# A change to a kernel

A Trainium2 kernel in Tile for eight cores. Each change is traced through the code before it is run; then its result is given, and at the end why.

## The inputs

From the reference program:

~~~python
kernel_name = 'mk_adaln_ffn_d2_seqx_r4_cb9d26'
~~~

The reference program's inputs, by name, type and shape, before any split over the cores:

~~~text
x: bfloat16 [4, 512, 256]
cond_8: bfloat16 [4, 8]
L0_cond_weight: bfloat16 [8, 256, 256]
L0_cond_mask: bfloat16 [256, 256]
L0_cond_bias: bfloat16 [256]
L0_ffn_router_w: bfloat16 [8, 256]
L0_ffn_expert_weights: bfloat16 [8, 256, 256]
L1_cond_W_base: bfloat16 [256, 256]
L1_cond_b_base: bfloat16 [256]
L1_cond_As: bfloat16 [8, 16, 256]
L1_cond_Bs: bfloat16 [8, 256, 16]
L1_ffn_gate_w: bfloat16 [256, 8]
L1_ffn_exp_gate: bfloat16 [8, 256, 352]
L1_ffn_exp_up: bfloat16 [8, 256, 352]
L1_ffn_exp_down: bfloat16 [8, 352, 256]
L1_ffn_sh_gate: bfloat16 [2, 256, 352]
L1_ffn_sh_up: bfloat16 [2, 256, 352]
L1_ffn_sh_down: bfloat16 [2, 352, 256]
~~~

## The kernel

This version passes the check below.

~~~python
from contextlib import ExitStack
from concourse import bass, mybir
from concourse.libnrt import (
    PhysicalAddress,
    get_dma_mask_from_physical,
    logical_to_physical_core_id,
)
BF = mybir.dt.bfloat16
F32 = mybir.dt.float32
ACT = mybir.ActivationFunctionType
OP = mybir.AluOpType
AX = mybir.AxisListType
CORES = [list(range(8))]
T = 256
D = 256
E = 8
F = 352
SENDS = (((0, 128, 0, 256),), ((0, 128, 0, 128), (0, 128, 128, 80), (0, 48, 208, 48), (48, 80, 208, 48)))
STORES = (((0, 128, 1),), ((0, 48, 3), (48, 80, 4)))
FCH = ((0, 128), (128, 128), (256, 96))
SLOTS = 128
WIDE = (0, 128, F - 128)
def input_shard_spec():
    return {
        "x": (("core_a", "core_b"), "hbm", None),
        "L0_cond_weight": (None, ("core_a", "core_b", "hbm"), None),
        "L0_cond_mask": (("core_a", "core_b", "hbm"), None),
    }
def kernel(tc, ins, outs):
    nc = tc.nc
    out = outs[0]
    out_rows = out[:, :, :].flatten_outer_dims().rearrange("(r c p) d -> p r c d", r=8, p=128)
    PE, DVE, ACTE, SP = (mybir.EngineType.PE, mybir.EngineType.DVE, mybir.EngineType.Activation, mybir.EngineType.SP)
    POOL = mybir.EngineType.Pool
    with (
        tc.sbuf_pool(name="const", bufs=1) as cp,
        tc.sbuf_pool(name="wts", bufs=1) as wp,
        tc.sbuf_pool(name="work", bufs=1) as sb,
        tc.sbuf_pool(name="rot", bufs=6) as rot,
        tc.psum_pool(name="ps", bufs=7) as ps,
        tc.psum_pool(name="ps1", bufs=1) as ps1,
        tc.tile_pool(name="dram", bufs=1, space=bass.MemoryType.DRAM) as dp,
    ):
        with tc.manual_schedule(engines={PE, DVE, ACTE, SP, POOL}):
            fins, gath = _compute(tc, ins, cp, wp, sb, rot, ps, ps1, dp)
        with tc.collective(replica_groups=CORES, shared_outs=[b[:] for b in gath], sems=sum(len(x) for x in SENDS)) as cc:
            n = 0
            for c, sends in enumerate(SENDS):
                for arm in tc.SwitchCoreId([POOL, SP, ACTE], n=256):
                    rank = arm.logical % 8
                    if rank == 0 and c == 0:
                        cc.wait_entry_barrier(synchronizes=[b[:] for b in gath])
                    if rank == 0:
                        nc.scalar.dma_start(out=out_rows[:, 0, c], in_=fins[c][:])
                        done = 0
                        for k, (p0, pn, need) in enumerate(STORES[c]):
                            rows = slice(p0, p0 + pn)
                            for m in range(done, need):
                                q0, qn, d0, dn = sends[m]
                                cc.wait_inc(
                                    cc.sems[n + m], 7 * 8, acquire=[gath[c][q0 : q0 + qn, :, d0 : d0 + dn]]
                                )
                            done = need
                            (nc.scalar if k % 2 else nc.sync).dma_start(out=out_rows[rows, 1:8, c], in_=gath[c][rows])
                        continue
                    me = arm.pa.phys
                    dst = logical_to_physical_core_id(arm.logical - rank, arm.node_id_4)
                    mask_ = get_dma_mask_from_physical(me, dst)
                    engines = [e for e in range(16) if mask_ >> e & 1][:8]
                    pa = PhysicalAddress.from_phys(dst, node_id=arm.node_id_4)
                    for m, (p0, pn, d0, dn) in enumerate(sends):
                        cc.remote_dma(
                            gath[c][p0 : p0 + pn, rank - 1, d0 : d0 + dn],
                            fins[c][p0 : p0 + pn, d0 : d0 + dn],
                            remote_sem=cc.sems[n + m],
                            pid=pa.pnc,
                            routing_id=pa.rid,
                            dma_engine_mask=sum(1 << e for e in engines),
                        )
                n += len(sends)
def _compute(tc, ins, cp, wp, sb, rot, ps, ps1, dp):
    PE, DVE, ACTE = (mybir.EngineType.PE, mybir.EngineType.DVE, mybir.EngineType.Activation)
    nc = tc.nc
    v, a, t, g = nc.vector, nc.scalar, nc.tensor, nc.gpsimd
    warm = cp.tile([128, D], BF, name="warm")
    v.memset(warm[:], 1.0)
    ones = warm[:, 0:128]
    ident = cp.tile([128, 128], BF, name="ident")
    g.affine_select(
        out=ident[:], in_=ones, pattern=[[-1, 128]], compare_op=OP.is_equal, fill=0.0, base=0, channel_multiplier=1
    )
    rows = cp.tile([128, D], BF, name="rows")
    v.memset(rows[:], 0.0)
    g.dma_start(out=rows[E : E + 1], in_=ins["L0_cond_bias"].rearrange("(a p) -> a p", a=1))
    g.dma_start(out=rows[0:E], in_=ins["L0_ffn_router_w"][:, :])
    wball = [cp.tile([128, 8, 32], BF, name=f"wball{tt}") for tt in range(2)]
    exchange = ExitStack()
    cc = exchange.enter_context(tc.collective(replica_groups=CORES, shared_outs=[b[:] for b in wball], sems=2))
    yall = cp.tile([128, 4, E], BF, name="yall")
    nc.sync.dma_start(out=yall[:], in_=ins["cond_8"][:, :].unsqueeze(0).to_broadcast([128, 4, E]))
    wsl = cp.tile([128, 2, D], BF, name="wsl")
    a.dma_start(out=wsl[:], in_=ins["L0_cond_weight"].rearrange("e (o h) t -> (e o) h t", h=2))
    mask = cp.tile([32, D], BF, name="mask")
    nc.sync.dma_start(out=mask[:], in_=ins["L0_cond_mask"][:, :])
    xn = cp.tile([128, 2, D], BF, name="xn")
    a.dma_start(out=xn[:], in_=ins["x"][0].rearrange("(c p) d -> p c d", p=128))
    Bs = cp.tile([128, 2, E, 16], BF, name="Bs")
    we = wp.tile([128, 2, E, D], BF, name="we")
    def load_expert(h, c):
        nc.sync.dma_start(
            out=we[:, c, 2 * h : 2 * h + 2],
            in_=ins["L0_ffn_expert_weights"][2 * h : 2 * h + 2, c * 128 : c * 128 + 128, :].rearrange("e p o -> p e o"),
        )
    for h, c in ((0, 0), (1, 0), (2, 0), (0, 1)):
        load_expert(h, c)
    a.preload_act_table(ACT.Exp)
    idle = ps.tile([128, D], F32, name="big")
    def keep_warm(n):
        for _ in range(n):
            t.matmul(idle[:], lhsT=ones, rhs=warm[:], start=True, stop=True)
    keep_warm(11)
    by_row = ident[:].rearrange("p (e o) -> p o e", e=E)
    rsel = cp.tile([128, 16], F32, name="rsel")
    v.tensor_reduce(out=rsel[:], in_=by_row, axis=AX.X, op=OP.add)
    esel = cp.tile([128, E], F32, name="esel")
    v.tensor_reduce(out=esel[:], in_=ident[:].rearrange("p (e o) -> p e o", e=E), axis=AX.X, op=OP.add)
    ysel = cp.tile([128, 4, E], F32, name="ysel")
    v.tensor_tensor(out=ysel[:], in0=yall[:], in1=esel[:].unsqueeze(1).to_broadcast([128, 4, E]), op=OP.mult)
    ycol = cp.tile([128, 4], F32, name="ycol")
    v.tensor_reduce(out=ycol[:], in_=ysel[:], axis=AX.X, op=OP.add)
    yrep = cp.tile([128, 4, 16], BF, name="yrep")
    v.tensor_tensor(
        out=yrep[:], in0=rsel[:].unsqueeze(1).to_broadcast([128, 4, 16]),
        in1=ycol[:].unsqueeze(2).to_broadcast([128, 4, 16]), op=OP.mult,
    )
    pw = [ps.tile([128, 4, 16, 2], F32, name="big") for tt in range(2)]
    def weighted_rows(tt):
        for h in range(2):
            t.matmul(
                pw[tt][:, :, :, h], lhsT=wsl[:, h, tt * 128 : tt * 128 + 128], rhs=yrep[:], start=True, stop=True
            )
    tpm = ps1.tile([128, 2, 32], BF, name="tp")
    for tt in range(2):
        t.transpose(tpm[:, tt], mask[:, tt * 128 : tt * 128 + 128], ident[0:32, 0:32])
    maskT = cp.tile([128, 2, 32], BF, name="maskT")
    v.tensor_copy(maskT[:], tpm[:])
    weighted_rows(0)
    weighted_rows(1)
    keep_warm(1)
    send = [cp.tile([128, 4, 2, 32], BF, name=f"send{tt}") for tt in range(2)]
    for tt in range(2):
        v.tensor_tensor(
            out=send[tt][:],
            in0=pw[tt][:].rearrange("p b o h -> p b (o h)").unsqueeze(2).to_broadcast([128, 4, 2, 32]),
            in1=maskT[:, tt].unsqueeze(1).unsqueeze(1).to_broadcast([128, 4, 2, 32]),
            op=OP.mult,
        )
    a.copy(we[0:1, 1, 2, 0:1], send[0][0:1, 0, 0, 0:1])
    idx = cp.tile([128, 128, E], BF, name="idx")
    g.tensor_copy(idx[:], ident[:].unsqueeze(2).to_broadcast([128, 128, E]))
    w1 = cp.tile([128, 2, 128], BF, name="w1")
    g.memset(w1[:], 0.0)
    ybc = cp.tile([128, E], BF, name="ybc")
    pid = g.partition_id()
    g.dma_start(out=ybc[:], in_=ins["cond_8"][bass.ds(pid // 2, 1), :].to_broadcast([128, E]))
    for tt in range(2):
        inc = cc.remote_dma_broadcast_einops(
            wball[tt][:], send[tt][:].rearrange("p b k f -> p (b k) f"), remote_sem=cc.sems[tt],
            rearrange="R p S f -> S p R f",
        )
    for tt in range(2):
        cc.wait_inc(cc.sems[tt], inc, acquire=[wball[tt][:]])
    exchange.close()
    for h, c in ((1, 1), (2, 1), (3, 0), (3, 1)):
        load_expert(h, c)
    for o in range(2):
        nc.sync.dma_start(out=Bs[:, o], in_=ins["L1_cond_Bs"][:, o * 128 : o * 128 + 128, :].rearrange("e p r -> p e r"))
    wbase = cp.tile([128, 2, D], BF, name="wbase")
    nc.sync.dma_start(out=wbase[:], in_=ins["L1_cond_W_base"].rearrange("(c p) t -> p c t", p=128))
    As = cp.tile([128, D], BF, name="As")
    nc.sync.dma_start(out=As[:], in_=ins["L1_cond_As"].rearrange("e r c -> (e r) c"))
    sgu = [[wp.tile([128, 2, F], BF, name=f"sgu{k}{i}") for i in range(2)] for k in range(2)]
    rgu = [wp.tile([128, 2, E, F], BF, name=f"rgu{k}") for k in range(2)]
    for i in range(2):
        for k, key in enumerate(("gate", "up")):
            nc.sync.dma_start(out=sgu[k][i][:], in_=ins["L1_ffn_sh_" + key][i].rearrange("(c p) f -> p c f", p=128))
    for e in range(E):
        for k, key in enumerate(("gate", "up")):
            nc.sync.dma_start(
                out=rgu[k][:, :, e], in_=ins["L1_ffn_exp_" + key][e].rearrange("(c p) f -> p c f", p=128)
            )
    sdn = [wp.tile([128, 3, D], BF, name=f"sdn{i}") for i in range(2)]
    for i in range(2):
        src = ins["L1_ffn_sh_down"][i]
        nc.sync.dma_start(out=sdn[i][:, 0:2], in_=src[0:256].rearrange("(c p) d -> p c d", p=128))
        nc.sync.dma_start(out=sdn[i][0:96, 2], in_=src[256:F])
    rdn = wp.tile([128, E, 3, D], BF, name="rdn")
    w1d = dp.tile([2 * E, T], BF, name="w1d")
    wbc = sb.tile([128, 2 * E, T], BF, name="wbc")
    def load_down(e):
        nc.sync.dma_start(out=rdn[:, e, 0:2], in_=ins["L1_ffn_exp_down"][e, 0:256].rearrange("(c p) d -> p c d", p=128))
        nc.sync.dma_start(out=rdn[32:128, e, 2], in_=ins["L1_ffn_exp_down"][e, 256:F])
    for e in range(4):
        load_down(e)
    rows1 = cp.tile([128, D], BF, name="rows1")
    v.memset(rows1[:], 0.0)
    g.dma_start(out=rows1[0:1], in_=ins["L1_cond_b_base"].rearrange("(a p) -> a p", a=1))
    gw = cp.tile([128, 2, E], BF, name="gw")
    g.dma_start(out=gw[:], in_=ins["L1_ffn_gate_w"].rearrange("(c p) e -> p c e", p=128))
    rwT = sb.tile([128, 2, E], BF, name="rwT")
    b1T = sb.tile([128, 2, 1], BF, name="b1T")
    xT = sb.tile([128, 2, T], BF, name="xT")
    tpx = ps.tile([128, 2, T], BF, name="big")
    for d in range(2):
        for c in range(2):
            t.transpose(tpx[:, d, c * 128 : c * 128 + 128], xn[:, c, d * 128 : d * 128 + 128], ident[:])
    a.copy(xT[:], tpx[:])
    keep_warm(2)
    px = [ps.tile([128, 2, 128], F32, name="big") for c in range(2)]
    for c in range(2):
        for o in range(2):
            t.matmul(
                px[c][:, o], lhsT=xn[:, c, o * 128 : o * 128 + 128], rhs=ident[:], start=o == 0, stop=False,
                skip_group_check=True,
            )
    ph = [ps.tile([128, T], F32, name="big") for o in range(2)]
    for o in range(2):
        t.matmul(
            ph[o][:], lhsT=rows[:, o * 128 : o * 128 + 128], rhs=ident[:, E : E + 1].to_broadcast([128, T]),
            start=True, stop=False,
        )
    keep_warm(1)
    h0b = sb.tile([128, 2, T], BF, name="h0b")
    h0l = sb.tile([128, 2, T], BF, name="h0l")
    for tt in range(2):
        for o in range(2):
            t.matmul(
                ph[o][:], lhsT=wball[tt][:, 4 * o : 4 * o + 4].rearrange("p r f -> p (r f)"), rhs=xT[:, tt],
                start=False, stop=tt == 1,
            )
    tpr = ps1.tile([128, 2, 128], BF, name="tp")
    for o in range(2):
        t.transpose(tpr[:, o], rows[:, o * 128 : o * 128 + 128], ident[:])
    for o in range(2):
        a.copy(h0b[:, o], ph[o][:])
    a.copy(rwT[:], tpr[:, :, 0:E])
    for o in (0, 1):
        v.tensor_tensor(out=h0l[:, o], in0=ph[o][:], in1=h0b[:, o], op=OP.subtract)
    G0 = sb.tile([128, E, D], BF, name="G0")
    G1 = sb.tile([128, 4, D], BF, name="G1")
    dg1 = sb.tile([128, 128, 4], BF, name="dg1")
    pend = {}
    def expert_pair(c, e, halves=(0, 1)):
        if 0 in halves:
            pend[c, e] = ps.tile([128, 2, D], F32, name="big")
        pg = pend[c, e]
        for h in halves:
            t.matmul(pg[:], lhsT=h0b[:, h, c * 128 : c * 128 + 128], rhs=we[:, h, e : e + 2], start=h == 0, stop=h == 1)
    def expert_copy(c, e):
        a.copy(G0[:, e : e + 2], pend.pop((c, e))[:])
    m8 = sb.tile([128, 2, 8], F32, name="m80")
    yprod = sb.tile([128, E], F32, name="yprod")
    yown = sb.tile([128, 1], F32, name="yown")
    v.scalar_tensor_tensor(
        out=yprod[:], in0=ybc[:], scalar=1.0, in1=esel[:], op0=OP.mult, op1=OP.mult, accum_out=yown[:, 0:1]
    )
    dl = sb.tile([128, 2, 2, 8], F32, name="dl0")
    ex = sb.tile([128, 2, 2, 8], F32, name="ex0")
    mk0 = sb.tile([128, 2, E], F32, name="mk0")
    em = sb.tile([128, 2, E], F32, name="em0")
    s8 = sb.tile([128, 2, 1], F32, name="s80")
    r8 = sb.tile([128, 2, 1], F32, name="r80")
    s2 = sb.tile([128, 2, 1], F32, name="s20")
    den = sb.tile([128, 2, 1], F32, name="den0")
    rd = sb.tile([128, 2, 1], F32, name="rd0")
    w0 = sb.tile([128, 2, E], BF, name="w0")
    q = sb.tile([128, 2, E], F32, name="q0")
    rb = sb.tile([128, 2], F32, name="rb0")
    dg = sb.tile([128, 128, E], BF, name="dg0")
    dr = sb.tile([128, 2, 128], BF, name="dr0")
    h0s = sb.tile([128, E, 2, 128], BF, name="h0s")
    x1T = sb.tile([128, 2, T], BF, name="x1T")
    h1 = sb.tile([128, 2, T], BF, name="h1")
    chunk = [slice(c * 128, c * 128 + 128) for c in range(2)]
    wide = [128, 2, E]
    Asy = sb.tile([128, D], BF, name="Asy")
    g.tensor_scalar(out=Asy[:], in0=As[:], scalar1=yown[:, 0:1], scalar2=None, op0=OP.mult)
    gath = [wp.tile([128, 7, D], BF, name=f"gath{c}") for c in range(2)]
    for b in gath:
        g.memset(b[:], 0.0)
    g.memset(rdn[0:32, :, 2], 0.0)
    slot = cp.tile([128, 128, 4], BF, name="slot")
    g.iota(slot[:], pattern=[[1, 128], [0, 4]], base=1, channel_multiplier=0, allow_small_or_imprecise_dtypes=True)
    upto = cp.tile([128, 128], BF, name="upto")
    g.affine_select(
        out=upto[:], in_=ones, pattern=[[1, 128]], compare_op=OP.is_ge, fill=0.0, base=0, channel_multiplier=-1
    )
    half = cp.tile([128, 1], F32, name="half")
    g.iota(half[:], pattern=[[0, 1]], base=1, channel_multiplier=1, allow_small_or_imprecise_dtypes=True)
    g.tensor_scalar(out=half[:], in0=half[:], scalar1=0.5, scalar2=None, op0=OP.mult)
    extra = sb.tile([128, 2, D], F32, name="extra")
    g.memset(extra[:], 0.0)
    for e in (0, 2, 4):
        expert_pair(0, e, (0,))
    plg = ps1.tile([128, 2, E], F32, name="tp")
    for c in range(2):
        for n, (h_, o) in enumerate([(h0b, 0), (h0b, 1), (h0l, 0), (h0l, 1)]):
            t.matmul(plg[:, c], lhsT=h_[:, o, c * 128 : c * 128 + 128], rhs=rwT[:, o, 0:E], start=n == 0, stop=n == 3)
    expert_pair(0, 0, (1,))
    expert_pair(0, 2, (1,))
    expert_pair(0, 4, (1,))
    for c in range(2):
        v.max(out=m8[:, c], in_=plg[:, c])
    v.tensor_tensor(out=dl[:, :, 0], in0=plg[:], in1=m8[:, :, 0:1].to_broadcast(wide), op=OP.subtract)
    v.tensor_tensor(out=dl[:, :, 1], in0=m8[:], in1=m8[:, :, 0:1].to_broadcast(wide), op=OP.subtract)
    a.activation(ex[:, :, 0], dl[:, :, 0], ACT.Exp)
    a.activation(ex[:, :, 1], dl[:, :, 1], ACT.Exp)
    v.tensor_tensor(out=mk0[:], in0=plg[:], in1=m8[:, :, 1:2].to_broadcast(wide), op=OP.is_ge)
    expert_copy(0, 0)
    expert_copy(0, 2)
    v.tensor_tensor(out=em[:], in0=ex[:, :, 0], in1=mk0[:], op=OP.mult)
    v.tensor_reduce(out=s8[:], in_=ex[:, :, 0], axis=AX.X, op=OP.add)
    v.tensor_tensor(out=s2[:], in0=ex[:, :, 1, 0:1], in1=ex[:, :, 1, 1:2], op=OP.add)
    v.scalar_tensor_tensor(out=den[:], in0=s8[:], scalar=1e-6, in1=s2[:], op0=OP.mult, op1=OP.add)
    v.reciprocal(rd[:], den[:])
    v.tensor_tensor(out=w0[:], in0=em[:], in1=rd[:].to_broadcast(wide), op=OP.mult)
    for e in (0, 4):
        v.tensor_tensor(
            out=dg[:, :, e : e + 4], in0=idx[:, :, e : e + 4],
            in1=w0[:, 0, e : e + 4].unsqueeze(1).to_broadcast([128, 128, 4]), op=OP.mult,
        )
    v.tensor_tensor(
        out=dg1[:], in0=idx[:, :, 0:4], in1=w0[:, 1, 0:4].unsqueeze(1).to_broadcast([128, 128, 4]), op=OP.mult
    )
    v.reciprocal(r8[:], s8[:])
    for c in range(2):
        v.scalar_tensor_tensor(
            out=q[:, c], in0=w0[:, c], scalar=r8[:, c], in1=ex[:, c, 0], op0=OP.mult, op1=OP.mult,
            accum_out=rb[:, c : c + 1],
        )
    for c in range(2):
        v.tensor_scalar(out=dr[:, c], in0=ident[:], scalar1=rb[:, c : c + 1], scalar2=None, op0=OP.mult)
    expert_copy(0, 4)
    expert_pair(0, 6)
    expert_pair(1, 0)
    expert_pair(1, 2)
    pb = ps.tile([128, 4, 128], F32, name="big")
    for k in range(4):
        t.matmul(
            pb[:, k], lhsT=w0[:, 1, k + 4 : k + 5].to_broadcast([128, 128]), rhs=ident[:], start=True, stop=True
        )
    tpb = ps1.tile([128, 4, 128], BF, name="tp")
    for c in range(2):
        t.transpose(tpb[:, c], Bs[:, c].rearrange("p e r -> p (e r)"), ident[:])
    for o in range(2):
        t.transpose(tpb[:, 2 + o], rows1[:, o * 128 : o * 128 + 128], ident[:])
    expert_copy(0, 6)
    BsT = sb.tile([128, D], BF, name="BsT")
    a.activation(BsT[:], tpb[:, 0:2].rearrange("p c o -> p (c o)"), ACT.Copy, scale=2.0)
    a.copy(b1T[:], tpb[:, 2:4, 0:1])
    a.copy(G1[:, 0:2], pend.pop((1, 0))[:])
    a.copy(G1[:, 2:4], pend.pop((1, 2))[:])
    for k in range(4, E):
        v.tensor_tensor(
            out=h0s[:, k], in0=h0b[:, :, chunk[1]], in1=pb[:, k - 4].unsqueeze(1).to_broadcast([128, 2, 128]), op=OP.mult
        )
    def bias_and_out(c):
        for o in range(2):
            t.matmul(px[c][:, o], lhsT=ones, rhs=dr[:, c], start=False, stop=True, skip_group_check=True)
        a.copy(x1T[:, :, chunk[c]], px[c][:])
    def combine0(es):
        for e in es:
            for o in range(2):
                t.matmul(
                    px[0][:, o], lhsT=G0[:, e, chunk[o]], rhs=dg[:, :, e], start=False, stop=False,
                    skip_group_check=True,
                )
    def combine1(es):
        for e in es:
            for o in range(2):
                t.matmul(
                    px[1][:, o], lhsT=G1[:, e, chunk[o]], rhs=dg1[:, :, e], start=False, stop=False,
                    skip_group_check=True,
                )
    def scaled1(e):
        for o in range(2):
            for h in range(2):
                t.matmul(
                    px[1][:, o], lhsT=we[:, h, e, chunk[o]], rhs=h0s[:, e, h], start=False, stop=False,
                    skip_group_check=True,
                )
    def condition(c):
        p1 = ps.tile([128, 2, 128], F32, name="big")
        for o in range(2):
            for k in range(2):
                t.matmul(p1[:, o], lhsT=w1T[:, k, chunk[o]], rhs=x1T[:, k, chunk[c]], start=k == 0, stop=k == 1)
        v.tensor_tensor(
            out=h1[:, :, chunk[c]], in0=p1[:], in1=b1T[:].to_broadcast([128, 2, 128]), op=OP.add
        )
    combine0(range(4))
    pwb = ps.tile([128, 2, D], F32, name="big")
    for c in range(2):
        for o in range(2):
            t.matmul(
                pwb[:, c, o * 128 : o * 128 + 128],
                lhsT=wbase[:, o, c * 128 : c * 128 + 128],
                rhs=ident[:],
                start=c == 0 and o == 0,
                stop=False,
                skip_group_check=True,
            )
    for c in range(2):
        t.matmul(
            pwb[:, c], lhsT=Asy[:, c * 128 : c * 128 + 128], rhs=BsT[:], start=False, stop=True, skip_group_check=True
        )
    w1T = sb.tile([128, 2, D], BF, name="w1T")
    a.copy(w1T[:], pwb[:])
    combine0(range(4, E))
    bias_and_out(0)
    combine1(range(4))
    scaled1(4)
    a.preload_act_table(ACT.Silu)
    condition(0)
    for e in range(5, E):
        scaled1(e)
    bias_and_out(1)
    plg = ps1.tile([128, 4, E], F32, name="tp")
    shared = [[ps.tile([128, 2, T], F32, name="big") for f in range(3)] for i in range(2)]
    def logits(c):
        for o in range(2):
            t.matmul(plg[:, c], lhsT=h1[:, o, chunk[c]], rhs=gw[:, o], start=o == 0, stop=o == 1)
    def shared_gate_up(i, c, chunks=(0, 1, 2)):
        for f in chunks:
            f0, fn = FCH[f]
            for k, w_ in enumerate((sgu[0][i], sgu[1][i])):
                for d in range(2):
                    t.matmul(
                        shared[i][f][0:fn, k, chunk[c]],
                        lhsT=w_[:, d, f0 : f0 + fn],
                        rhs=h1[:, d, chunk[c]],
                        start=d == 0,
                        stop=d == 1,
                    )
    sact = [sb.tile([128, 3, T], BF, name=f"sact{i}") for i in range(2)]
    def finish_shared(i, f):
        fn = FCH[f][1]
        s = rot.tile([128, T], BF, name="s")
        a.activation(s[0:fn], shared[i][f][0:fn, 0], ACT.Silu)
        v.tensor_tensor(out=sact[i][0:fn, f], in0=s[0:fn], in1=shared[i][f][0:fn, 1], op=OP.mult)
    logits(0)
    shared_gate_up(0, 0)
    condition(1)
    shared_gate_up(1, 0)
    logits(1)
    h1t = sb.tile([128, 2, D], BF, name="h1t")
    tph = ps.tile([128, 2, D], BF, name="big")
    for c in range(2):
        for d in range(2):
            t.transpose(tph[:, c, chunk[d]], h1[:, d, chunk[c]], ident[:])
    m81 = sb.tile([128, 2, 8], F32, name="m81")
    for c in range(2):
        v.max(out=m81[:, c], in_=plg[:, c])
    mk = sb.tile([128, 2, E], BF, name="mk1")
    v.tensor_tensor(out=mk[:], in0=plg[:, 0:2], in1=m81[:, :, 1:2].to_broadcast([128, 2, E]), op=OP.is_ge)
    a.copy(h1t[:], tph[:])
    sm = sb.tile([128, 2, 1], F32, name="sm1")
    v.tensor_tensor(out=sm[:], in0=m81[:, :, 0:1], in1=m81[:, :, 1:2], op=OP.add)
    u1 = sb.tile([128, 2, E], F32, name="u1")
    v.scalar_tensor_tensor(
        out=u1[:], in0=plg[:, 0:2], scalar=2.0, in1=sm[:].to_broadcast([128, 2, E]), op0=OP.mult, op1=OP.subtract
    )
    th = sb.tile([128, 2, E], F32, name="th1")
    a.activation(th[:], u1[:], ACT.Tanh, scale=0.5)
    shared_gate_up(0, 1, (0, 1))
    t.matmul(plg[:, 2], lhsT=upto[:], rhs=mk[:, 0], start=True, stop=True)
    t.matmul(plg[:, 3], lhsT=upto[:], rhs=mk[:, 1], start=True, stop=False)
    t.matmul(plg[:, 3], lhsT=ones, rhs=mk[:, 0], start=False, stop=True)
    shared_gate_up(0, 1, (2,))
    shared_gate_up(1, 1)
    v.tensor_tensor(out=w1[:, :, E : 2 * E], in0=plg[:, 2:4], in1=mk[:], op=OP.mult)
    sel = sb.tile([128, 2, 2, 128, 4], BF, name="sel")
    def select(c, q_):
        v.tensor_tensor(
            out=sel[:, c, q_], in0=slot[:],
            in1=w1[:, c, E + 4 * q_ : E + 4 * q_ + 4].unsqueeze(1).to_broadcast([128, 128, 4]), op=OP.is_equal,
        )
    xg = [sb.tile([128, 2, 128, 4], BF, name=f"xg{q_}") for q_ in range(2)]
    pxg = [None, None]
    def gather(q_):
        pxg[q_] = [ps.tile([128, 512], F32, name="big") for d in range(2)]
        for c in range(2):
            for d in range(2):
                t.matmul(
                    pxg[q_][d][:], lhsT=h1t[:, c, chunk[d]], rhs=sel[:, c, q_].rearrange("p s e -> p (s e)"),
                    start=c == 0, stop=c == 1,
                )
    def gather_copy(q_, d, engine_copy):
        engine_copy(xg[q_][:, d].rearrange("p s e -> p (s e)"), pxg[q_][d][:])
    select(0, 0)
    select(1, 0)
    most = sb.tile([128, 1], mybir.dt.int32, name="most")
    v.tensor_reduce(out=most[:], in_=plg[:, 3], axis=AX.X, op=OP.max)
    v.scalar_tensor_tensor(out=w1[:, :, 0:E], in0=th[:], scalar=1.0, in1=mk[:], op0=OP.add, op1=OP.mult)
    finish_shared(0, 0)
    finish_shared(0, 1)
    select(0, 1)
    select(1, 1)
    finish_shared(0, 2)
    gather(0)
    pt = ps1.tile([128, T], F32, name="tp")
    for c in range(2):
        t.matmul(pt[:, chunk[c]], lhsT=w1[:, c], rhs=ident[:], start=True, stop=True)
    w1s = sb.tile([2 * E, T], BF, name="w1s")
    finish_shared(1, 0)
    gather_copy(0, 0, a.copy)
    gather_copy(0, 1, v.tensor_copy)
    a.activation(w1s[:], pt[0 : 2 * E], ACT.Copy, scale=0.5)
    g.dma_start(out=w1d[:], in_=w1s[:])
    nc.sync.dma_start(out=wbc[:], in_=w1d[:].unsqueeze(0).to_broadcast([128, 2 * E, T]))
    for e in range(4, E):
        load_down(e)
    gather(1)
    finish_shared(1, 1)
    finish_shared(1, 2)
    gather_copy(1, 0, a.copy)
    gather_copy(1, 1, a.copy)
    act = [sb.tile([128, 3, 128], BF, name=f"act{e}") for e in range(E)]
    y1 = [sb.tile([128, D], BF, name=f"y1{e}") for e in range(E)]
    place = sb.tile([128, E, T], BF, name="place")
    def routed(e):
        q_, i = divmod(e, 4)
        pgu = [ps.tile([128, 3, 128], F32, name="big") for k in range(2)]
        for k in range(2):
            for f, f0 in enumerate(WIDE):
                for d in range(2):
                    t.matmul(
                        pgu[k][:, f], lhsT=rgu[k][:, d, e, f0 : f0 + 128], rhs=xg[q_][:, d, :, i], start=d == 0,
                        stop=d == 1,
                    )
        s = rot.tile([128, 3, 128], BF, name="s3")
        a.activation(s[:], pgu[0][:], ACT.Silu)
        v.tensor_tensor(out=act[e][:], in0=s[:], in1=pgu[1][:], op=OP.mult)
    def down_routed(e):
        py = ps.tile([128, D], F32, name="big")
        for f in range(3):
            t.matmul(py[:], lhsT=act[e][:, f], rhs=rdn[:, e, f], start=f == 0, stop=f == 2)
        a.copy(y1[e][:], py[:])
    def place_tokens(e):
        v.scalar_tensor_tensor(
            out=place[:, e], in0=wbc[:, E + e], scalar=half[:, 0:1], in1=wbc[:, e], op0=OP.is_equal, op1=OP.mult
        )
    for e in range(E):
        routed(e)
        if e > 0:
            down_routed(e - 1)
        if 3 <= e <= 6:
            place_tokens(2 * e - 6)
            place_tokens(2 * e - 5)
    down_routed(E - 1)
    more = nc.values_load(
        most[127:128, 0:1], engines=[PE, DVE, ACTE], skip_runtime_bounds_check_because="it is only compared"
    )
    with tc.If(more > SLOTS):
        slot2 = sb.tile([128, 128], BF, name="slot2")
        v.tensor_scalar(out=slot2[:], in0=slot[:, :, 0], scalar1=float(SLOTS), scalar2=None, op0=OP.add)
        half2 = sb.tile([128, 1], F32, name="half2")
        v.tensor_scalar(out=half2[:], in0=half[:], scalar1=SLOTS / 2, scalar2=None, op0=OP.add)
        sel2 = sb.tile([128, 2, 128], BF, name="sel2")
        xg2 = sb.tile([128, 2, 128], BF, name="xg2")
        s2_ = sb.tile([128, 128], BF, name="silu2")
        act2 = sb.tile([128, 3, 128], BF, name="act2")
        y2 = sb.tile([128, D], BF, name="y2")
        place2 = sb.tile([128, T], BF, name="place2")
        for e in range(E):
            for c in range(2):
                v.tensor_tensor(
                    out=sel2[:, c], in0=slot2[:], in1=w1[:, c, E + e : E + e + 1].to_broadcast([128, 128]),
                    op=OP.is_equal,
                )
            p2 = ps1.tile([128, 2, 128], F32, name="tp")
            for d in range(2):
                for c in range(2):
                    t.matmul(p2[:, d], lhsT=h1t[:, c, chunk[d]], rhs=sel2[:, c], start=c == 0, stop=c == 1)
            v.tensor_copy(xg2[:], p2[:])
            for f, f0 in enumerate(WIDE):
                p2 = ps1.tile([128, 2, 128], F32, name="tp")
                for k in range(2):
                    for d in range(2):
                        t.matmul(
                            p2[:, k], lhsT=rgu[k][:, d, e, f0 : f0 + 128], rhs=xg2[:, d], start=d == 0, stop=d == 1
                        )
                a.activation(s2_[:], p2[:, 0], ACT.Silu)
                v.tensor_tensor(out=act2[:, f], in0=s2_[:], in1=p2[:, 1], op=OP.mult)
            p2 = ps1.tile([128, D], F32, name="tp")
            for f in range(3):
                t.matmul(p2[:], lhsT=act2[:, f], rhs=rdn[:, e, f], start=f == 0, stop=f == 2)
            v.tensor_copy(y2[:], p2[:])
            v.scalar_tensor_tensor(
                out=place2[:], in0=wbc[:, E + e], scalar=half2[:, 0:1], in1=wbc[:, e], op0=OP.is_equal, op1=OP.mult
            )
            p2 = ps1.tile([128, 2, D], F32, name="tp")
            for c in range(2):
                t.matmul(p2[:, c], lhsT=place2[:, chunk[c]], rhs=y2[:], start=True, stop=True)
            v.tensor_tensor(out=extra[:], in0=p2[:], in1=extra[:], op=OP.add)
    steps = [(sact[i][0:fn, f], sdn[i][0:fn, f]) for i in range(2) for f, (_, fn) in enumerate(FCH)]
    steps += [(place[:, e], y1[e]) for e in range(E)]
    fins = [sb.tile([128, D], BF, name=f"fin{c}") for c in range(2)]
    def down(c, d0, dn):
        acc = ps.tile([128, dn], F32, name="big")
        for d in range(2):
            lo, hi = max(d0, d * 128), min(d0 + dn, d * 128 + 128)
            if lo < hi:
                t.matmul(
                    acc[:, lo - d0 : hi - d0], lhsT=x1T[:, d, chunk[c]], rhs=ident[:, lo - d * 128 : hi - d * 128],
                    start=lo == d0, stop=False, skip_group_check=True,
                )
        for n, (lhs, rhs) in enumerate(steps):
            t.matmul(
                acc[:], lhsT=lhs[:, chunk[c]], rhs=rhs[:, d0 : d0 + dn], start=False, stop=n == len(steps) - 1,
                skip_group_check=True,
            )
        v.tensor_tensor(out=fins[c][:, d0 : d0 + dn], in0=acc[:], in1=extra[:, c, d0 : d0 + dn], op=OP.add)
    down(0, 0, 256)
    down(1, 0, 128)
    down(1, 128, 80)
    down(1, 208, 48)
    return fins, gath
~~~

## The check

Each version is built for the chip and then run in the instruction-level simulator with its race detector on. The run must end, and the outputs must be finite and agree with the reference within bounds. A version can fail by a data race, a semaphore race, a deadlock, NaN or inf, wrong values, a read of memory that it has not written, or a refusal by the build. The simulator fills memory that was never written with NaN and refuses most reads of bytes that still belong to an earlier tile. Tile gives a tile its slot at its first write; tiles of one tag take their slots in the order in which the code first writes them, while other ready work may be reordered; a deadlock over slots is found when the kernel is built.

## Change 1, to the kernel above

~~~diff
--- before.py
+++ after.py
@@ -200,8 +200,6 @@
     def load_down(e):
         nc.sync.dma_start(out=rdn[:, e, 0:2], in_=ins["L1_ffn_exp_down"][e, 0:256].rearrange("(c p) d -> p c d", p=128))
         nc.sync.dma_start(out=rdn[32:128, e, 2], in_=ins["L1_ffn_exp_down"][e, 256:F])
-    for e in range(4):
-        load_down(e)
     rows1 = cp.tile([128, D], BF, name="rows1")
     v.memset(rows1[:], 0.0)
     g.dma_start(out=rows1[0:1], in_=ins["L1_cond_b_base"].rearrange("(a p) -> a p", a=1))
@@ -285,10 +283,6 @@
     wide = [128, 2, E]
     Asy = sb.tile([128, D], BF, name="Asy")
     g.tensor_scalar(out=Asy[:], in0=As[:], scalar1=yown[:, 0:1], scalar2=None, op0=OP.mult)
-    gath = [wp.tile([128, 7, D], BF, name=f"gath{c}") for c in range(2)]
-    for b in gath:
-        g.memset(b[:], 0.0)
-    g.memset(rdn[0:32, :, 2], 0.0)
     slot = cp.tile([128, 128, 4], BF, name="slot")
     g.iota(slot[:], pattern=[[1, 128], [0, 4]], base=1, channel_multiplier=0, allow_small_or_imprecise_dtypes=True)
     upto = cp.tile([128, 128], BF, name="upto")
@@ -298,6 +292,10 @@
     half = cp.tile([128, 1], F32, name="half")
     g.iota(half[:], pattern=[[0, 1]], base=1, channel_multiplier=1, allow_small_or_imprecise_dtypes=True)
     g.tensor_scalar(out=half[:], in0=half[:], scalar1=0.5, scalar2=None, op0=OP.mult)
+    gath = [wp.tile([128, 7, D], BF, name=f"gath{c}") for c in range(2)]
+    for b in gath:
+        g.memset(b[:], 0.0)
+    g.memset(rdn[0:32, :, 2], 0.0)
     extra = sb.tile([128, 2, D], F32, name="extra")
     g.memset(extra[:], 0.0)
     for e in (0, 2, 4):
@@ -477,7 +475,11 @@
     t.matmul(plg[:, 3], lhsT=ones, rhs=mk[:, 0], start=False, stop=True)
     shared_gate_up(0, 1, (2,))
     shared_gate_up(1, 1)
+    pt = ps1.tile([128, T], F32, name="tp")
+    for c in range(2):
+        t.matmul(pt[:, chunk[c]], lhsT=w1[:, c], rhs=ident[:], start=True, stop=True)
     v.tensor_tensor(out=w1[:, :, E : 2 * E], in0=plg[:, 2:4], in1=mk[:], op=OP.mult)
+    v.scalar_tensor_tensor(out=w1[:, :, 0:E], in0=th[:], scalar=1.0, in1=mk[:], op0=OP.add, op1=OP.mult)
     sel = sb.tile([128, 2, 2, 128, 4], BF, name="sel")
     def select(c, q_):
         v.tensor_tensor(
@@ -500,25 +502,23 @@
     select(1, 0)
     most = sb.tile([128, 1], mybir.dt.int32, name="most")
     v.tensor_reduce(out=most[:], in_=plg[:, 3], axis=AX.X, op=OP.max)
-    v.scalar_tensor_tensor(out=w1[:, :, 0:E], in0=th[:], scalar=1.0, in1=mk[:], op0=OP.add, op1=OP.mult)
     finish_shared(0, 0)
     finish_shared(0, 1)
     select(0, 1)
     select(1, 1)
     finish_shared(0, 2)
     gather(0)
-    pt = ps1.tile([128, T], F32, name="tp")
-    for c in range(2):
-        t.matmul(pt[:, chunk[c]], lhsT=w1[:, c], rhs=ident[:], start=True, stop=True)
     w1s = sb.tile([2 * E, T], BF, name="w1s")
+    a.activation(w1s[:], pt[0 : 2 * E], ACT.Copy, scale=0.5)
+    a.dma_start(out=w1d[:], in_=w1s[:])
+    for e in range(2):
+        load_down(e)
+    nc.sync.dma_start(out=wbc[:], in_=w1d[:].unsqueeze(0).to_broadcast([128, 2 * E, T]))
+    for e in range(2, E):
+        load_down(e)
     finish_shared(1, 0)
     gather_copy(0, 0, a.copy)
-    gather_copy(0, 1, v.tensor_copy)
-    a.activation(w1s[:], pt[0 : 2 * E], ACT.Copy, scale=0.5)
-    g.dma_start(out=w1d[:], in_=w1s[:])
-    nc.sync.dma_start(out=wbc[:], in_=w1d[:].unsqueeze(0).to_broadcast([128, 2 * E, T]))
-    for e in range(4, E):
-        load_down(e)
+    gather_copy(0, 1, a.copy)
     gather(1)
     finish_shared(1, 1)
     finish_shared(1, 2)
@@ -549,18 +549,44 @@
         v.scalar_tensor_tensor(
             out=place[:, e], in0=wbc[:, E + e], scalar=half[:, 0:1], in1=wbc[:, e], op0=OP.is_equal, op1=OP.mult
         )
+    steps = [(sact[i][0:fn, f], sdn[i][0:fn, f]) for i in range(2) for f, (_, fn) in enumerate(FCH)]
+    fins = [sb.tile([128, D], BF, name=f"fin{c}") for c in range(2)]
+    def down_shared(c, d0, dn):
+        acc = ps.tile([128, dn], F32, name="big")
+        for d in range(2):
+            lo, hi = max(d0, d * 128), min(d0 + dn, d * 128 + 128)
+            if lo < hi:
+                t.matmul(
+                    acc[:, lo - d0 : hi - d0], lhsT=x1T[:, d, chunk[c]], rhs=ident[:, lo - d * 128 : hi - d * 128],
+                    start=lo == d0, stop=False, skip_group_check=True,
+                )
+        for lhs, rhs in steps:
+            t.matmul(
+                acc[:], lhsT=lhs[:, chunk[c]], rhs=rhs[:, d0 : d0 + dn], start=False, stop=False, skip_group_check=True
+            )
+        return acc
+    def scatter(acc, c, d0, dn):
+        for e in range(E):
+            t.matmul(
+                acc[:], lhsT=place[:, e, chunk[c]], rhs=y1[e][:, d0 : d0 + dn], start=False, stop=e == E - 1,
+                skip_group_check=True,
+            )
+        v.tensor_tensor(out=fins[c][:, d0 : d0 + dn], in0=acc[:], in1=extra[:, c, d0 : d0 + dn], op=OP.add)
     for e in range(E):
         routed(e)
-        if e > 0:
-            down_routed(e - 1)
-        if 3 <= e <= 6:
-            place_tokens(2 * e - 6)
-            place_tokens(2 * e - 5)
+        if e > 1:
+            down_routed(e - 2)
+        if e >= 4:
+            place_tokens(2 * e - 8)
+            place_tokens(2 * e - 7)
+        if e == 5:
+            more = nc.values_load(
+                most[127:128, 0:1], engines=[PE, DVE, ACTE], skip_runtime_bounds_check_because="it is only compared"
+            )
+    down_routed(E - 2)
+    acc = down_shared(0, 0, 256)
     down_routed(E - 1)
-    more = nc.values_load(
-        most[127:128, 0:1], engines=[PE, DVE, ACTE], skip_runtime_bounds_check_because="it is only compared"
-    )
-    with tc.If(more > SLOTS):
+    with tc.If(more > SLOTS, preferred_fallthrough_block=False):
         slot2 = sb.tile([128, 128], BF, name="slot2")
         v.tensor_scalar(out=slot2[:], in0=slot[:, :, 0], scalar1=float(SLOTS), scalar2=None, op0=OP.add)
         half2 = sb.tile([128, 1], F32, name="half2")
@@ -602,26 +628,7 @@
             for c in range(2):
                 t.matmul(p2[:, c], lhsT=place2[:, chunk[c]], rhs=y2[:], start=True, stop=True)
             v.tensor_tensor(out=extra[:], in0=p2[:], in1=extra[:], op=OP.add)
-    steps = [(sact[i][0:fn, f], sdn[i][0:fn, f]) for i in range(2) for f, (_, fn) in enumerate(FCH)]
-    steps += [(place[:, e], y1[e]) for e in range(E)]
-    fins = [sb.tile([128, D], BF, name=f"fin{c}") for c in range(2)]
-    def down(c, d0, dn):
-        acc = ps.tile([128, dn], F32, name="big")
-        for d in range(2):
-            lo, hi = max(d0, d * 128), min(d0 + dn, d * 128 + 128)
-            if lo < hi:
-                t.matmul(
-                    acc[:, lo - d0 : hi - d0], lhsT=x1T[:, d, chunk[c]], rhs=ident[:, lo - d * 128 : hi - d * 128],
-                    start=lo == d0, stop=False, skip_group_check=True,
-                )
-        for n, (lhs, rhs) in enumerate(steps):
-            t.matmul(
-                acc[:], lhsT=lhs[:, chunk[c]], rhs=rhs[:, d0 : d0 + dn], start=False, stop=n == len(steps) - 1,
-                skip_group_check=True,
-            )
-        v.tensor_tensor(out=fins[c][:, d0 : d0 + dn], in0=acc[:], in1=extra[:, c, d0 : d0 + dn], op=OP.add)
-    down(0, 0, 256)
-    down(1, 0, 128)
-    down(1, 128, 80)
-    down(1, 208, 48)
+    scatter(acc, 0, 0, 256)
+    for d0, dn in ((0, 128), (128, 80), (208, 48)):
+        scatter(down_shared(1, d0, dn), 1, d0, dn)
     return fins, gath
~~~

### Trace

1. The diff in order.
- `load_down` for experts 0 to 3 leaves the early SP queue.
- The `gath` and `rdn[0:32, :, 2]` memsets move below the `half` lines on the Pool engine.
- `pt` (pool `ps1`, tag `tp`) and its two matmuls move above the `w1[:, :, E : 2 * E]` write. The `w1[:, :, 0:E]` write moves up behind that one.
- The `w1s` activation moves earlier, and `w1d` is now stored from ACT. Two `load_down` calls precede the `wbc` load and six follow it.
- `gather_copy(0, 1)` changes from DVE to ACT.
- `steps`, `fins`, `down_shared` and `scatter` replace `down`. The loop lags `down_routed` by two, places tokens later, and loads `more` at e = 5.
- The `If` gains an option, and `acc` for chunk 0 (tag `big`) opens before it.

2. Loads of `rdn`. Could a down matmul read an expert that is never loaded? `range(2)` and `range(2, E)` give 0, 1 and 2 to 7, all eight. Each loads partitions 0 to 127 of columns 0:2 and 32:128 of column 2; the memset covers 0:32 of column 2. All of this is written before `down_routed(0)` in the text, so it closes as a tracked read after write.

3. Pool memsets. `gath` is still created inside `_compute` and zeroed before it is returned. The collective that receives into it opens after `_compute`. `slot`, `upto` and `half` do not use `gath`. Closed.

4. The loop. `down_routed(e - 2)` for e = 2 to 7 covers 0 to 5; then come 6 and 7. `place_tokens` gets 0,1 at e = 4, 2,3 at e = 5, 4,5 at e = 6 and 6,7 at e = 7. Every `y1[e]` and `place[:, e]` is written before `scatter`. At e = 5 `most` has long been written in the text. Closed.

5. Accumulation in `acc`. For (0, 0, 256): d = 0 writes columns 0:128 with `start=True`, and d = 1 writes 128:256 with `start=False` onto bits cleared by the first start, so it overwrites; the Trainium skill's PSUM page gives both rules. The six shared steps follow with no stop, then eight scatter matmuls, the last with `stop`. For (128, 80), only d = 1 is live, and lo = 128 equals d0, so it starts. For (208, 48), lo = 208 starts as well. The `If` body uses `ps1` only, so the open `acc` bank is not disturbed by it. The final add reads `extra` after the `If`. Closed.

6. `big` slots near the tail: seven. `routed` takes two, `down_routed` one, and `acc` one that is held over the `If`. `down_routed(E - 1)` still has slots whose earlier readers precede it in the text. Closed.

7. Engines. ACT may read PSUM for `a.copy` of `pxg[0][1]`, and ACT may issue a plain bf16 DMA. `wbc` reads `w1d` after the ACT store, a tracked dependency. Closed.

8. The moved `pt`. What does it read? In the changed text:
`t.matmul(pt[:, chunk[c]], lhsT=w1[:, c], ...)` for c = 0, 1
`v.tensor_tensor(out=w1[:, :, E : 2 * E], in0=plg[:, 2:4], in1=mk[:], ...)`
`v.scalar_tensor_tensor(out=w1[:, :, 0:E], ...)`.
The only earlier writer of `w1` is `g.memset(w1[:], 0.0)`. Taken alone, the matmuls see 0 in all 128 columns, not NaN. `w1s` would be 0, `wbc` 0, and `place` 0, because 0 never equals `half`, which is at least 0.5. The routed experts would vanish: a value fault, provided the run gets that far.

9. Where does `pt` live? `ps1` has `bufs=1`, and every tile named `tp` shares the single slot. The tile before it is `plg = ps1.tile([128, 4, E], F32, name="tp")`. Its accessors are the logits matmuls, the `v.max` pair, `mk`, `u1`, the count matmuls into `plg[:, 2]` and `plg[:, 3]`, the `w1[:, :, E : 2 * E]` product, and `v.tensor_reduce(out=most[:], in_=plg[:, 3], ...)`.
In the text before the change, all of these stood above `pt`. Now the last two stand below the first write of `pt`.

10. Can the slot free up anyway? The first matmul into `pt` (c = 0, output `pt[:, 0:128]`) needs the slot, so it waits until all accessors of `plg` are done, including the product and the reduce on DVE.
The product writes `w1[:, 0:2, 8:16]`. The `pt` matmuls read `w1[:, 0]` and `w1[:, 1]`, all 128 columns each, so columns 8:16 overlap. The product comes later in the text, so it is a write after read and must wait for both matmuls.
The edges are: matmul c = 0 into `pt` waits for the release of `plg`; the release waits for the product; the product waits for matmul c = 0. The cycle has three links and none depends on timing.

11. Does any line break the cycle? A second slot would, but `ps1` has `bufs=1`, and `ps` with 7 plus `ps1` with 1 uses all 8 banks. Reordering cannot help: moving the product ahead of the matmul would violate the recorded write after read, and `pt` can be neither first-written earlier nor share the slot with a live `plg`. The `most` reduce, in turn, sits behind the product on DVE in the written order, so it is blocked too and also holds `plg`. The matmuls are therefore never issued, and everything behind them on PE, `gather(0)` included, stops.

12. Weighing. Steps 2 to 7 close. Step 8 gives a certain value fault, but it needs `pt` to be written. Step 10 blocks that write on every schedule and is met when slots are assigned, at the build. The forecast is a deadlock over the single `tp` slot between `pt` and `plg`; the zero weights lie behind it and are never reached.

Verdict before the run: it deadlocks (chance of passing: 2 in 100).

### Result

The version deadlocked.

~~~text
concourse.bass_interp.DeadlockException: Deadlock detected!
Tile tp_542 (needed by I-543, InstMatmult from kernel.py::480) is waiting for a slot of tag 'tp' (without tag= or offset=, a tile's tag is its name) of pool 'ps1' (bufs=1); all of that tag's slots are held by tp_454.
If the tiles on a line above must be live at the same time, raise bufs= for their tag or give some of them another tag.
Core 0, ins I-544, InstMatmult from kernel.py::480 deadlocked waiting for instruction I-543, InstMatmult from kernel.py::480 to start in instruction I-544
Core 0, ins I-545, InstTensorTensor from kernel.py::481 deadlocked waiting for instruction I-543, InstMatmult from kernel.py::480 to complete in instruction I-545
Core 0, ins I-545, InstTensorTensor from kernel.py::481 deadlocked waiting for instruction I-544, InstMatmult from kernel.py::480 to complete in instruction I-545
Core 0, ins I-546, InstTensorScalarPtr from kernel.py::482 deadlocked waiting for instruction I-543, InstMatmult from kernel.py::480 to complete in instruction I-546
Core 0, ins I-546, InstTensorScalarPtr from kernel.py::482 deadlocked waiting for instruction I-544, InstMatmult from kernel.py::480 to complete in instruction I-546
Core 0, ins I-546, InstTensorScalarPtr from kernel.py::482 deadlocked waiting for instruction I-545, InstTensorTensor from kernel.py::481 to start in instruction I-546
Core 0, ins I-550, InstTensorTensor from kernel.py::485 deadlocked waiting for instruction I-545, InstTensorTensor from kernel.py::481 to complete in instruction I-550
Core 0, ins I-550, InstTensorTensor from kernel.py::485 deadlocked waiting for instruction I-546, InstTensorScalarPtr from kernel.py::482 to start in instruction I-550
Core 0, ins I-551, InstTensorTensor from kernel.py::485 deadlocked waiting for instruction I-545, InstTensorTensor from kernel.py::481 to complete in instruction I-551
Core 0, ins I-551, InstTensorTensor from kernel.py::485 deadlocke
~~~

## Trying a fix

Step 10 found it: tp_542 is `pt`, tp_454 is `plg`; I-543/I-544 are its matmuls, I-545 the product waiting on both. Step 8's zero weights follow. `pt` must come after both `w1` writes; directly behind the `most` reduce cures both and stays before `gather(0)`.

~~~diff
--- before.py
+++ after.py
@@ -476,7 +476,4 @@
     shared_gate_up(0, 1, (2,))
     shared_gate_up(1, 1)
-    pt = ps1.tile([128, T], F32, name="tp")
-    for c in range(2):
-        t.matmul(pt[:, chunk[c]], lhsT=w1[:, c], rhs=ident[:], start=True, stop=True)
     v.tensor_tensor(out=w1[:, :, E : 2 * E], in0=plg[:, 2:4], in1=mk[:], op=OP.mult)
     v.scalar_tensor_tensor(out=w1[:, :, 0:E], in0=th[:], scalar=1.0, in1=mk[:], op0=OP.add, op1=OP.mult)
@@ -503,4 +500,7 @@
     most = sb.tile([128, 1], mybir.dt.int32, name="most")
     v.tensor_reduce(out=most[:], in_=plg[:, 3], axis=AX.X, op=OP.max)
+    pt = ps1.tile([128, T], F32, name="tp")
+    for c in range(2):
+        t.matmul(pt[:, chunk[c]], lhsT=w1[:, c], rhs=ident[:], start=True, stop=True)
     finish_shared(0, 0)
     finish_shared(0, 1)
~~~

Every reader of `plg` now precedes `pt`, so the slot can be released, and both matmuls read finished weights. PE waits there for DVE, but that DVE work needs only earlier matmuls and the Tanh, so no new cycle appears. `gather(0)` still takes the slots of `tph` and `shared[0][0]`. The remaining risk is a fault hidden by the deadlock, chiefly `acc` held open across the `If`; one `big` slot of seven is affordable, so passing is likely. Chance of passing: 86 in 100.

The patched version passed the check.

The pass confirms the order for the simulator; the patched version was not run on a chip. The patch cures the fault and keeps `pt` ahead of `gather(0)`. By the same reading, moving the `most` reduce and `pt` above `select(0, 0)` and `select(1, 0)`, still below both `w1` writes, would mend it too. The forecast's "needs only earlier matmuls and the Tanh" is false: the selects also read `slot`, and the `w1` writes follow its memset, both Pool work.

## Why change 1 failed

The deciding rule comes from the message: a tile waits while all slots of its tag are held. A slot is released only after the last access of its tile, so in a tag with one slot no such access may wait, even through an overwrite of an operand, for the next tile's first writer. Before the change `pt` stood after `gather(0)`, behind every reader of `plg` and both `w1` writes, which protected the slot and the values.

On a chip. The build stops while the instructions are being ordered, so no program exists and nothing reaches a chip.

The trace in hindsight. The forecast before the first run, a deadlock at the build, was right, and step 10 decided it. Two of its three links are printed in the message; the third, the slot waiting for the product, follows from the code. Steps 9 and 11 named the `most` reduce as a second holder of `plg`, and the patch puts `pt` behind that reduce too.

Step 8 named a second fault, zero weights, which was not run, since the build stopped first. The patched version does not have it, because both `w1` writes now stand above the matmuls. Its pass also agrees with the closings of steps 2 to 7 for the simulator, as far as the check's inputs exercise them; whether they enter the `If` body is not shown.

To carry over. When a tile's first write is moved up in a tag with one slot, list every remaining access of the previous tile of that tag and check that none of them now follows in the text and waits for the moved instruction, directly, as an overwrite of its operand does, or through another instruction that waits for it.
